# A change to a kernel

A Trainium2 kernel in Tile for eight cores. Each change is traced through the code before it is run; then its result is given, and at the end why.

## The inputs

From the reference program:

~~~python
kernel_name = 'mk_adaln_d1_jaxref_r4_33bfbf'
~~~

The reference program's inputs, by name, type and shape, before any split over the cores:

~~~text
L0_attn_x: bfloat16 [2, 2048, 512]
L0_attn_w_qkv: bfloat16 [1536, 512]
L0_attn_w_swiglu: bfloat16 [4096, 512]
L0_attn_w_out: bfloat16 [512, 2048]
L0_ffn_gate_w: bfloat16 [512, 8]
L0_ffn_w1: bfloat16 [8, 512, 256]
L0_ffn_b1: bfloat16 [8, 256]
L0_ffn_w2: bfloat16 [8, 256, 512]
L0_ffn_b2: bfloat16 [8, 512]
L0_ffn_shared_w1: bfloat16 [512, 512]
L0_ffn_shared_b1: bfloat16 [512]
L0_ffn_shared_w2: bfloat16 [512, 512]
L0_ffn_shared_b2: bfloat16 [512]
L0_c: bfloat16 [2, 512]
L0_wmod: bfloat16 [512, 3072]
~~~

## The kernel

This version passes the check below. Lines that stand in the diff are not repeated here, as marked.

~~~python
import numpy as np
import concourse.bass as bass
import concourse.tile as tile
from concourse import mybir
from concourse.masks import make_identity
from concourse.libnrt import PhysicalAddress, get_dma_mask_from_physical, logical_to_physical_core_id
from contextlib import ExitStack
BF = mybir.dt.bfloat16
F32 = mybir.dt.float32
AF = mybir.ActivationFunctionType
OP = mybir.AluOpType
EPS = 1.1920929e-07
GROUPS = [list(range(8))]
ALL = ("core_a", "core_b", "hbm")
def input_shard_spec():
    return {
        "L0_attn_x": ("core_a", ("core_b", "hbm"), None),
        "L0_attn_w_swiglu": (ALL, None),
        "L0_attn_w_out": (None, ALL),
        "L0_wmod": (None, ALL),
    }
def kernel(tc, ins, outs):
    nc = tc.nc
    out = outs[0]
    x = ins["L0_attn_x"][:]
    c = ins["L0_c"][:]
    w_qkv = ins["L0_attn_w_qkv"][:]
    w_sw = ins["L0_attn_w_swiglu"][:]
    w_out = ins["L0_attn_w_out"][:]
    wmod = ins["L0_wmod"][:]
    gate_w = ins["L0_ffn_gate_w"][:]
    w1 = ins["L0_ffn_w1"][:]
    b1 = ins["L0_ffn_b1"][:]
    w2 = ins["L0_ffn_w2"][:]
    b2 = ins["L0_ffn_b2"][:]
    sw1 = ins["L0_ffn_shared_w1"][:]
# ... lines 37 to 43 stand in the diff
        for r in range(8):
# ... lines 45 to 51 stand in the diff
        cp = st.enter_context(tc.tile_pool(name="const", bufs=1))
# ... lines 53 to 77 stand in the diff
        make_identity(nc, ident[:])
        ones = cp.tile([128, 128], BF, name="ones")
# ... lines 80 to 85 stand in the diff
        nc.gpsimd.affine_select(out=tri[:], in_=ones[:], compare_op=OP.is_ge, fill=0.0,
                                base=0, pattern=[[1, 128]], channel_multiplier=-1)
        identf = cp.tile([128, 128], F32, name="identf")
        warm = mm_tile(name="warm")
        def warm_pe(n):
            for _ in range(n):
                nc.tensor.matmul(warm[:], lhsT=zeros[:, 0:128], rhs=zeros[:], start=True, stop=True)
        def rsqrt(dst, src):
# ... lines 94 to 103 stand in the diff
        wsT = [cp.tile([128, 8, 4, 128], BF, name=f"wsT{i}", tag=f"A{i}") for i in range(4)]
        my_wo = [cp.tile([128, 512], BF, name=f"my_wo{j}") for j in range(2)]
        woT = [cp.tile([128, 8, 512], BF, name=f"woT{j}") for j in range(2)]
        mine = cp.tile([128, 8], F32, name="mine")
        every = cp.tile([128, 8, 8], F32, name="every")
        def ln_stats(mv, src):
            bs = wp.tile([128, 6], F32, name="bs", bufs=4)
            nc.vector.bn_stats(out=bs[:], in_=src)
            nc.vector.bn_aggr(out=mv, in_=bs[:])
        def ln_apply(dst_bf, src, mv, rs):
            nc.vector.tensor_scalar(out=dst_bf, in0=src, scalar1=mv[:, 0:1], scalar2=rs, op0=OP.subtract, op1=OP.mult)
        def layernorm_tile(src, dst_bf):
            mv = wp.tile([128, 2], F32, name="mv", bufs=4)
            ln_stats(mv[:], src)
            rs = wp.tile([128, 1], F32, name="rs", bufs=4)
            nc.vector.tensor_scalar(out=rs[:], in0=mv[:, 1:2], scalar1=1e-5, scalar2=None, op0=OP.add)
            rsqrt(rs[:], rs[:])
# ... lines 121 to 280 stand in the diff
        qps = []
        def q_proj(t):
# ... lines 283 to 289 stand in the diff
            q_norm(t)
        def q_sigmoid(t):
            th = wp.tile([128, 512], F32, name="th", tag="f32t", bufs=3)
            nc.scalar.activation(th[:], qps[t][:], AF.Tanh, scale=qst[:, t:t + 1])
# ... lines 294 to 343 stand in the diff
        brow = cp.tile([20, 128], BF, name="brow")
# ... lines 345 to 353 stand in the diff
        def load_moe():
            for dst in (sws[0:1, 0, 0, 0:1], w1s[0:1, 0, 0, 0:1], w1s[0:1, 4, 0, 0:1], sws[0:1, 1, 0, 0:1], w2s[0:1, 0, 0, 0:1], w2s[0:1, 4, 0, 0:1]):
                nc.gpsimd.memset(dst, 0.0)
            nc.sync.dma_start(sws[:, 0, :, :], sw1.rearrange("(k p) h -> p k h", p=128))
            for e in range(0, 8, 4):
                nc.sync.dma_start(w1s[:, e:e + 4, :, :].rearrange("p e k h -> p (e k) h"), w1[e:e + 4].rearrange("e (k p) h -> p (e k) h", p=128))
            nc.sync.dma_start(sws[:, 1, :, :], sw2.rearrange("(k p) h -> p k h", p=128))
            for e in range(0, 8, 4):
                nc.sync.dma_start(w2s[:, e:e + 4, :, :].rearrange("p e k h -> p (e k) h"), w2[e:e + 4].rearrange("e (k p) h -> p (e k) h", p=128))
        yT = cp.tile([128, 4, 512], BF, name="yT", tag="E")
        crs = cp.tile([128, 8, 8], F32, name="crs")
        crb = cp.tile([128, 8], F32, name="crb")
        car = cp.tile([128, 4, 2, 4], F32, name="car")
        def carries():
            nc.vector.tensor_tensor(out=crs[:], in0=every[:], in1=ctab[:, 0:8].unsqueeze(2).to_broadcast([128, 8, 8]), op=OP.mult)
            nc.vector.tensor_reduce(out=crb[:], in_=crs[:].rearrange("p r f -> p f r"), axis=mybir.AxisListType.X, op=OP.add)
            nc.vector.tensor_tensor(out=car[:].rearrange("p t i b -> p t (i b)"), in0=pre[:].rearrange("p t i b -> p t (i b)"),
                                    in1=crb[:].unsqueeze(1).to_broadcast([128, 4, 8]), op=OP.add)
        def cum(src, t):
            ps = mm_tile((128, 4, 128), name="cum")
# ... lines 374 to 404 stand in the diff
            for i in range(4):
                gps = mm_tile((128, 4, 128), name="gps2")
                ups = mm_tile((128, 4, 128), name="ups")
                for g0, ps in ((4, gps), (0, ups)):
                    for r in range(4):
                        for k in range(4):
                            nc.tensor.matmul(ps[:, r, :], lhsT=wsT[i][:, g0 + r, k, :], rhs=yT[:, k, tok], start=(k == 0), stop=(k == 3))
                sg = wp.tile([128, 4, 128], BF, name="silu", tag="bft", bufs=4)
                nc.scalar.activation(sg[:], gps[:], AF.Silu)
# ... lines 414 to 448 stand in the diff
            nc.vector.tensor_scalar(out=dd[:, 0:1], in0=m8[:, 0:1], scalar1=m8[:, 1:2], scalar2=0.5, op0=OP.subtract, op1=OP.mult)
            nc.scalar.activation(dd[:, 0:1], dd[:, 0:1], AF.Tanh)
            nc.vector.tensor_scalar(out=dd[:, 1:2], in0=dd[:, 0:1], scalar1=-0.5, scalar2=0.5, op0=OP.mult, op1=OP.add)
            nc.vector.tensor_scalar(out=dd[:, 0:1], in0=dd[:, 0:1], scalar1=0.5, scalar2=0.5, op0=OP.mult, op1=OP.add)
            ga = wp.tile([128, 8], F32, name="gaa")
            nc.vector.tensor_scalar(out=ga[:], in0=ls[:], scalar1=m8[:, 0:1], scalar2=dd[:, 0:1], op0=OP.is_equal, op1=OP.mult)
            gb = wp.tile([128, 8], F32, name="gbb")
            nc.vector.tensor_scalar(out=gb[:], in0=ls[:], scalar1=m8[:, 1:2], scalar2=dd[:, 1:2], op0=OP.is_equal, op1=OP.mult)
            nc.vector.tensor_tensor(out=gates[:, t, 0:8], in0=ga[:], in1=gb[:], op=OP.add)
        def gate_transpose(t):
            tp = tp_tile("tpg")
            nc.tensor.transpose(tp[0:9, 0, :], gates[:, t, :], ident[:])
            nc.vector.tensor_copy(gT[0:9, t * 128:(t + 1) * 128], tp[0:9, 0, :])
            if t % 2:
                h = t // 2
                nc.sync.dma_start(gt_d[h], gT[0:8, h * 256:(h + 1) * 256])
                nc.sync.dma_start(gbc[h][:], gt_d[h].unsqueeze(0).to_broadcast([128, 8, 256]))
# ... lines 466 to 497 stand in the diff
        router(1)
        outproj(2)
        hs = cp.tile([128, 20, 512], BF, name="hs", tag="B")
# ... lines 501 to 508 stand in the diff
                        nc.tensor.matmul(ps[:, j, :], lhsT=sws[:, 0, k, (j0 + j) * 128:(j0 + j + 1) * 128], rhs=h2T[:, k, hh], start=(k == 0), stop=(k == 3))
                for j in range(2):
                    nc.scalar.activation(hs[:, 16 + j0 + j, hh], ps[:, j, :], AF.Gelu, bias=bcol[:, 16 + j0 + j:17 + j0 + j])
        def expert1(e, h):
            hh = slice(h * 256, (h + 1) * 256)
            ps = mm_tile((128, 2, 256), name="m1")
            for j in range(2):
                for k in range(4):
                    nc.tensor.matmul(ps[:, j, :], lhsT=w1s[:, e, k, j * 128:(j + 1) * 128], rhs=h2T[:, k, hh], start=(k == 0), stop=(k == 3))
            gl = wp.tile([128, 2, 256], BF, name="gl", bufs=6)
            for j in range(2):
                nc.scalar.activation(gl[:, j, :], ps[:, j, :], AF.Gelu, bias=bcol[:, e * 2 + j:e * 2 + j + 1])
            nc.vector.tensor_tensor(out=hs[:, e * 2:e * 2 + 2, hh], in0=gl[:], in1=gbc[h][:, e:e + 1, :].to_broadcast([128, 2, 256]), op=OP.mult)
        shared1(0)
        outproj(3)
        h2_transpose(2)
        for e in range(8):
            expert1(e, 0)
            if e == 2:
                router(2)
            if e == 3:
# ... lines 530 to 539 stand in the diff
        pieces = [(0, 0, 512), (1, 0, 512), (2, 0, 256), (2, 256, 512), (3, 0, 256), (3, 256, 512)]
        gat = [cp.tile([128, 7, c1 - c0], BF, name=f"gat{i}", tag=f"A{i}" if i < 4 else ("K2", "K1")[i - 4]) for i, (t, c0, c1) in enumerate(pieces)]
        ov = out[:, :, :].rearrange("b (r t p) d -> t p (b r) d", r=4, t=4)
        with tc.collective(replica_groups=GROUPS, shared_outs=[g[:] for g in gat], sems=len(pieces)) as cc:
            for t, c0, c1 in pieces:
                ps = mm_tile((128, c1 - c0), name="m2")
                tok = slice(t * 128, (t + 1) * 128)
                nc.tensor.matmul(ps[:], lhsT=gT[:, tok], rhs=b2s[:, c0:c1], start=True, stop=False)
                for j in range(4):
                    nc.tensor.matmul(ps[:], lhsT=hs[:, 16 + j, tok], rhs=sws[:, 1, j, c0:c1], start=False, stop=False)
                for e in range(8):
# ... lines 551 to 557 stand in the diff
                phys = [logical_to_physical_core_id(base + r, arm.node_id_4) for r in range(8)]
                rank = arm.logical % 8
                me = int(arm) % 128
                if rank == 0:
                    cc.wait_entry_barrier(synchronizes=[g[:] for g in gat])
                    total = sum(bin(get_dma_mask_from_physical(p, me)).count("1") for p in phys[1:])
                    for i, (t, c0, c1) in enumerate(pieces):
                        nc.sync.dma_start(ov[t, :, 0, c0:c1], yo[:, t, c0:c1])
                        cc.wait_inc(cc.sems[i], total, acquire=[gat[i][:]])
                        nc.sync.dma_start(ov[t, :, 1:8, c0:c1], gat[i][:])
                else:
                    root = PhysicalAddress.from_phys(phys[0], node_id=arm.node_id_4)
                    mask = get_dma_mask_from_physical(me, phys[0])
                    for i, (t, c0, c1) in enumerate(pieces):
                        cc.remote_dma(gat[i][:, rank - 1, :], yo[:, t, c0:c1], remote_sem=cc.sems[i],
                                      pid=root.pnc, routing_id=root.rid, dma_engine_mask=mask)
~~~

## The check

Each version is built for the chip and then run in the instruction-level simulator with its race detector on. The run must end, and the outputs must be finite and agree with the reference within bounds. A version can fail by a data race, a semaphore race, a deadlock, NaN or inf, wrong values, a read of memory that it has not written, or a refusal by the build. The simulator fills memory that was never written with NaN and refuses most reads of bytes that still belong to an earlier tile. Tile gives a tile its slot at its first write; tiles of one tag take their slots in the order in which the code first writes them, while other ready work may be reordered; a deadlock over slots is found when the kernel is built. The race detector takes semaphore waits and drains, with what follows from them, as order. Queue order serves between TensorE's matmuls and transposes, except in the row-tile case below; on another engine it does not order a compute instruction's write after an earlier compute instruction's read, whatever the distance. It also counts as data races, when nothing orders them, two engines on one PSUM bank and 32-partition quadrant, reads included; two matmuls from different row tiles of one tiling mode into one bank and quadrant; and two Pool instructions in which different Q7 cores both read or both write the same 16 partitions, the cores being counted from each operand's start partition. A wait on an engine's compute instruction covers its earlier compute instructions. Most reads of SBUF or PSUM bytes last written under another tensor's name are refused, padding included.

## Change 1, to the kernel above

~~~diff
--- before.py
+++ after.py
@@ -37,7 +37,6 @@
     sb1 = ins["L0_ffn_shared_b1"][:]
     sw2 = ins["L0_ffn_shared_w2"][:]
     sb2 = ins["L0_ffn_shared_b2"][:]
-    pid = nc.sync.partition_id()
     tab = np.zeros((8, 128, 9), np.float32)
     for p in range(8):
         tab[p, :, 8] = p // 4
@@ -45,7 +44,7 @@
             if r // 4 == p // 4 and r < p:
                 tab[p, :, r] = 1.0
     tab_d = nc.inline_tensor(tab, name="core_tab")
-    gb_d = nc.dram_tensor("gate_rows", [8, 128], F32)
+    gb_d = nc.dram_tensor("gate_rows", [16, 128], F32)
     gt_d = nc.dram_tensor("expert_gates", [2, 8, 256], BF)
     with ExitStack() as st:
         st.enter_context(tc.manual_schedule(engines={mybir.EngineType.PE, mybir.EngineType.Pool, mybir.EngineType.DVE, mybir.EngineType.Activation, mybir.EngineType.SP}))
@@ -53,25 +52,30 @@
         wp = st.enter_context(tc.tile_pool(name="work", bufs=2))
         pp = st.enter_context(tc.tile_pool(name="psum", bufs=2, space=bass.MemoryType.PSUM))
         def mm_tile(shape=(128, 512), name="mm"):
-            return pp.tile(list(shape), F32, name=name, tag="mm", bufs=6)
+            return pp.tile(list(shape), F32, name=name, tag="mm", bufs=5)
         def tp_tile(name="tp"):
-            return pp.tile([128, 8, 128], BF, name=name, tag="tp", bufs=2)
+            return pp.tile([128, 4, 128], BF, name=name, tag="tp", bufs=3)
+        def small_tile(shape, name):
+            full = pp.tile([128, 32], F32, name=name, tag="tp", bufs=3)
+            return full
+        xs = cp.tile([128, 4, 512], BF, name="xs")
+        wk_nat = cp.tile([128, 4, 512], BF, name="wk_nat", tag="G")
         crow = cp.tile([2, 512], BF, name="crow")
         nc.scalar.dma_start(crow[:], c)
-        qn_kv = cp.tile([128, 512], BF, name="qn_kv")
-        qn_q = cp.tile([64, 512], BF, name="qn_q")
-        wq_v = w_qkv.rearrange("(t r c) d -> t r c d", t=3, r=8)
+        nc.sync.dma_start(xs[:, 0, :], x[0, 0:128, :])
         wm = cp.tile([128, 4, 384], BF, name="wm")
         nc.scalar.dma_start(wm[:], wmod.rearrange("(k p) n -> p k n", p=128))
-        for t in (1, 2):
-            nc.sync.dma_start(qn_kv[(t - 1) * 64:t * 64, :], wq_v[t, bass.ds(pid, 1), :, :].rearrange("o c d -> (o c) d"))
-        xs = cp.tile([128, 4, 512], BF, name="xs")
-        nc.scalar.dma_start(xs[:, 0, :], x[0, 0:128, :])
+        nc.sync.dma_start(xs[:, 1, :], x[0, 128:256, :])
+        nc.sync.dma_start(wk_nat[:], w_qkv[512:1024, :].rearrange("(a p) d -> p a d", p=128))
+        pid = nc.sync.partition_id()
         ctab = cp.tile([128, 9], F32, name="ctab")
         nc.sync.dma_start(ctab[:], tab_d[bass.ds(pid, 1), :, :].rearrange("o a b -> (o a) b"))
-        for t in range(1, 4):
+        qn = cp.tile([128, 512], BF, name="qn")
+        wq_v = w_qkv.rearrange("(t r c) d -> t r c d", t=3, r=8)
+        for i, t in enumerate((2, 0)):
+            nc.sync.dma_start(qn[i * 64:(i + 1) * 64, :], wq_v[t, bass.ds(pid, 1), :, :].rearrange("o c d -> (o c) d"))
+        for t in range(2, 4):
             nc.sync.dma_start(xs[:, t, :], x[0, t * 128:(t + 1) * 128, :])
-        nc.sync.dma_start(qn_q[:], wq_v[0, bass.ds(pid, 1), :, :].rearrange("o c d -> (o c) d"))
         sw_nat = cp.tile([128, 4, 512], BF, name="sw_nat", tag="S")
         wo_nat = cp.tile([128, 4, 256], BF, name="wo_nat")
         ident = cp.tile([128, 128], BF, name="ident")
@@ -80,6 +84,8 @@
         nc.vector.memset(ones[:], 1.0)
         zeros = cp.tile([128, 512], BF, name="zeros")
         nc.vector.memset(zeros[:], 0.0)
+        onef = cp.tile([128, 1], F32, name="onef")
+        nc.vector.memset(onef[:], 1.0)
         mhalf = cp.tile([128, 1], F32, name="mhalf")
         nc.vector.memset(mhalf[:], -0.5)
         tri = cp.tile([128, 128], BF, name="tri")
@@ -94,10 +100,9 @@
             nc.gpsimd.tensor_tensor(out=dst, in0=src, in1=mhalf[:].to_broadcast([128, src.shape[1]]), op=OP.pow)
         mymod = cp.tile([128, 6], F32, name="mymod")
         everym = cp.tile([128, 8, 6], F32, name="everym")
-        my_k = cp.tile([128, 4, 64], BF, name="my_k")
         my_v = cp.tile([128, 4, 64], BF, name="my_v")
         my_q = cp.tile([128, 4, 64], BF, name="my_q")
-        wkT = cp.tile([128, 8, 4, 64], BF, name="wkT", tag="K0")
+        wkT = cp.tile([128, 4, 512], BF, name="wkT", tag="K0")
         wvT = cp.tile([128, 8, 4, 64], BF, name="wvT", tag="K1")
         wqT = cp.tile([128, 8, 4, 64], BF, name="wqT", tag="K2")
         my_ws = [cp.tile([128, 4, 128], BF, name=f"my_ws{i}") for i in range(4)]
@@ -121,160 +126,181 @@
             ln_apply(dst_bf, src, mv, rs[:])
         modc = cp.tile([128, 24], F32, name="modc")
         hT = cp.tile([128, 4, 512], BF, name="hT")
-        def transpose_mod(xn, t, ln, dstT, eng):
+        def x_transpose(xn):
             tp = tp_tile("tpx")
             for d in range(4):
                 nc.tensor.transpose(tp[:, d, :], xn[:, d * 128:(d + 1) * 128], ident[:])
+            return tp
+        def modulate(tp, t, ln, dstT, on_act):
             sh, scl = 12 * ln, 12 * ln + 4
             for d in range(4):
                 dst = dstT[:, d, t * 128:(t + 1) * 128]
-                if eng == 0:
+                if d in on_act:
+                    nc.scalar.activation(dst, tp[:, d, :], AF.Identity,
+                                         scale=modc[:, scl + d:scl + d + 1], bias=modc[:, sh + d:sh + d + 1])
+                else:
                     nc.vector.tensor_scalar(out=dst, in0=tp[:, d, :], scalar1=modc[:, scl + d:scl + d + 1],
                                             scalar2=modc[:, sh + d:sh + d + 1], op0=OP.mult, op1=OP.add)
-                else:
-                    nc.scalar.activation(dst, tp[:, d, :], AF.Identity,
-                                         scale=modc[:, scl + d:scl + d + 1], bias=modc[:, sh + d:sh + d + 1])
         cs = ExitStack()
-        cc = cs.enter_context(tc.collective(replica_groups=GROUPS, shared_outs=[everym[:], wkT[:], wvT[:], wqT[:], *[w[:] for w in wsT], *[w[:] for w in woT], every[:]], sems=11))
+        cc = cs.enter_context(tc.collective(replica_groups=GROUPS, shared_outs=[everym[:], wvT[:], wqT[:], *[w[:] for w in wsT], *[w[:] for w in woT], every[:]], sems=10))
         sems = list(cc.sems)
         def send(dst, src, pat):
             s = sems.pop(0)
             inc = cc.remote_dma_broadcast_einops(dst, src, remote_sem=s, repeat=pat)
             cc.wait_inc(s, inc, acquire=[dst])
-        cps = mm_tile((128, 8), "cps")
+        cps = small_tile((128, 8), "cps")
         warm_pe(2)
         for k in range(4):
             nc.tensor.matmul(cps[:, 2 * k:2 * k + 2], lhsT=crow[:, k * 128:(k + 1) * 128], rhs=ident[0:2, 0:2], start=True, stop=True)
         ce = cp.tile([128, 8], F32, name="ce")
-        nc.scalar.activation(ce[:], cps[:], AF.Exp, scale=-1.0)
+        nc.scalar.activation(ce[:], cps[:, 0:8], AF.Exp, scale=-1.0)
         nc.vector.tensor_scalar(out=ce[:], in0=ce[:], scalar1=1.0, scalar2=None, op0=OP.add)
         nc.vector.reciprocal(ce[:], ce[:])
         sc = cp.tile([128, 4, 2], BF, name="sc")
-        nc.vector.tensor_tensor(out=sc[:].rearrange("p a b -> p (a b)"), in0=cps[:], in1=ce[:], op=OP.mult)
-        mps = mm_tile((128, 3, 2), "mps")
-        warm_pe(3)
+        nc.vector.tensor_tensor(out=sc[:].rearrange("p a b -> p (a b)"), in0=cps[:, 0:8], in1=ce[:], op=OP.mult)
+        mps = small_tile((128, 6), "mps")
+        warm_pe(2)
         for i in range(3):
             for k in range(4):
-                nc.tensor.matmul(mps[:, i, :], lhsT=wm[:, k, i * 128:(i + 1) * 128], rhs=sc[:, k, :], start=(k == 0), stop=(k == 3))
-        nc.scalar.activation(mymod[:].rearrange("p (b i) -> p i b", i=3), mps[:], AF.Copy)
-        send(everym[:], mymod[:], "R p f -> S p R f")
-        warm_pe(1)
+                nc.tensor.matmul(mps[:, 2 * i:2 * i + 2], lhsT=wm[:, k, i * 128:(i + 1) * 128], rhs=sc[:, k, :], start=(k == 0), stop=(k == 3))
         mv1 = cp.tile([128, 4, 2], F32, name="mv1")
         rs1 = cp.tile([128, 4], F32, name="rs1")
+        bs0 = wp.tile([128, 6], F32, name="bs", bufs=4)
+        nc.vector.bn_stats(out=bs0[:], in_=xs[:, 0, :])
+        nc.vector.tensor_copy(mymod[:, 0:3], mps[:, 0:6:2])
+        nc.vector.tensor_tensor(out=mymod[:, 3:6], in0=mps[:, 1:6:2], in1=mymod[:, 0:3], op=OP.subtract)
+        nc.vector.bn_aggr(out=mv1[:, 0, :], in_=bs0[:])
+        nc.vector.tensor_scalar(out=rs1[:, 0:1], in0=mv1[:, 0:1, 1], scalar1=1e-5, scalar2=None, op0=OP.add)
+        send(everym[:], mymod[:], "R p f -> S p R f")
+        rsqrt(rs1[:, 0:1], rs1[:, 0:1])
+        warm_pe(3)
         xns = []
         def ln1_stats(t0, t1):
             for t in range(t0, t1):
                 ln_stats(mv1[:, t, :], xs[:, t, :])
             nc.vector.tensor_scalar(out=rs1[:, t0:t1], in0=mv1[:, t0:t1, 1], scalar1=1e-5, scalar2=None, op0=OP.add)
         def ln1_apply(t):
-            xn = wp.tile([128, 512], BF, name="xn", bufs=4)
+            xn = wp.tile([128, 512], BF, name="xn", bufs=6)
             ln_apply(xn[:], xs[:, t, :], mv1[:, t, :], rs1[:, t:t + 1])
             xns.append(xn)
         def send_w(dst, src):
             send(dst[:].rearrange("p r k c -> p r (k c)"), src[:].rearrange("p k c -> p (k c)"), "R p f -> S p R f")
-        tp = tp_tile("tpk")
-        for d in range(4):
-            nc.tensor.transpose(tp[:, d, :], qn_kv[:, d * 128:(d + 1) * 128], ident[:])
-        ln1_stats(0, 1)
-        nc.vector.tensor_copy(my_k[:], tp[:, 0:4, 0:64])
-        send_w(wkT, my_k)
-        rsqrt(rs1[:, 0:1], rs1[:, 0:1])
-        nc.vector.tensor_copy(my_v[:], tp[:, 0:4, 64:128])
-        send_w(wvT, my_v)
-        warm_pe(3)
+        hsq = cp.tile([128, 4, 512], BF, name="hsq", tag="E")
+        def h_sq(t):
+            tok = slice(t * 128, (t + 1) * 128)
+            nc.gpsimd.tensor_tensor(out=hsq[:, :, tok], in0=hT[:, :, tok], in1=hT[:, :, tok], op=OP.mult)
+        def ws_transpose(i, eng):
+            tp = tp_tile("tps")
+            for d in range(4):
+                nc.tensor.transpose(tp[:, d, :], sw_nat[:, i, d * 128:(d + 1) * 128], ident[:])
+            if eng == 0:
+                nc.vector.tensor_copy(my_ws[i][:], tp[:])
+            else:
+                nc.scalar.activation(my_ws[i][:], tp[:], AF.Copy)
+        ln1_apply(0)
+        ln1_stats(1, 2)
+        rsqrt(rs1[:, 1:2], rs1[:, 1:2])
+        tx0 = x_transpose(xns[0])
+        for a in range(0, 4, 2):
+            kp = pp.tile([128, 2, 4, 128], BF, name="kp", tag="mm", bufs=5)
+            for b in range(2):
+                for d in range(4):
+                    nc.tensor.transpose(kp[:, b, d, :], wk_nat[:, a + b, d * 128:(d + 1) * 128], ident[:])
+            nc.scalar.activation(wkT[:, :, a * 128:(a + 1) * 128], kp[:, 0], AF.Copy)
+            nc.vector.tensor_copy(wkT[:, :, (a + 1) * 128:(a + 2) * 128], kp[:, 1])
+        ln1_apply(1)
+        tx1 = x_transpose(xns[1])
         tp = tp_tile("tpq")
         for d in range(4):
-            nc.tensor.transpose(tp[:, d, 0:64], qn_q[:, d * 128:(d + 1) * 128], ident[0:64, 0:64])
-        nc.scalar.activation(my_q[:], tp[:, 0:4, 0:64], AF.Copy, scale=-1.0)
-        warm_pe(1)
-        ln1_stats(1, 2)
-        ln1_apply(0)
-        rsqrt(rs1[:, 1:2], rs1[:, 1:2])
-        send_w(wqT, my_q)
-        for dst in (sw_nat[0:1, 0, 0:1], wo_nat[0:1, 0, 0:1]):
-            nc.gpsimd.memset(dst, 0.0)
-        nc.sync.dma_start(sw_nat[:], w_sw.rearrange("(a p) d -> p a d", p=128))
-        nc.sync.dma_start(wo_nat[:], w_out.rearrange("(a p) f -> p a f", p=128))
-        mdif = cp.tile([128, 24], F32, name="mdif")
-        mdv = mdif[:].rearrange("p (r i) -> p r i", i=3)
-        nc.vector.tensor_tensor(out=mdv, in0=everym[:, :, 3:6], in1=everym[:, :, 0:3], op=OP.subtract)
-        nc.vector.scalar_tensor_tensor(out=modc[:].rearrange("p (r i) -> p r i", i=3), in0=mdv, scalar=ctab[:, 8:9],
+            nc.tensor.transpose(tp[:, d, :], qn[:, d * 128:(d + 1) * 128], ident[:])
+        nc.vector.scalar_tensor_tensor(out=modc[:].rearrange("p (r i) -> p r i", i=3), in0=everym[:, :, 3:6], scalar=ctab[:, 8:9],
                                        in1=everym[:, :, 0:3], op0=OP.mult, op1=OP.add)
         mod2 = modc[:].rearrange("p (l a) -> p l a", l=2)
         nc.vector.tensor_scalar(out=mod2[:, :, 4:8], in0=mod2[:, :, 4:8], scalar1=1.0, scalar2=None, op0=OP.add)
-        hsq = cp.tile([128, 4, 512], BF, name="hsq", tag="E")
-        def h_sq(t):
-            tok = slice(t * 128, (t + 1) * 128)
-            nc.vector.tensor_tensor(out=hsq[:, :, tok], in0=hT[:, :, tok], in1=hT[:, :, tok], op=OP.mult)
-        def ws_transpose(i):
-            tp = tp_tile("tps")
-            for d in range(4):
-                nc.tensor.transpose(tp[:, d, :], sw_nat[:, i, d * 128:(d + 1) * 128], ident[:])
-            nc.vector.tensor_copy(my_ws[i][:], tp[:, 0:4, :])
-        ln1_apply(1)
-        transpose_mod(xns[0], 0, 0, hT, 0)
-        transpose_mod(xns[1], 1, 0, hT, 1)
-        warm_pe(1)
+        nc.scalar.activation(my_v[:], tp[:, :, 0:64], AF.Copy)
+        send_w(wvT, my_v)
+        modulate(tx0, 0, 0, hT, (2, 3))
         h_sq(0)
-        ln1_stats(2, 3)
-        rsqrt(rs1[:, 2:3], rs1[:, 2:3])
-        ln1_stats(3, 4)
-        rsqrt(rs1[:, 3:4], rs1[:, 3:4])
-        ln1_apply(2)
+        nc.scalar.activation(my_q[:], tp[:, :, 64:128], AF.Copy, scale=-1.0)
+        nc.gpsimd.memset(sw_nat[0:1, 0, 0:1], 0.0)
+        nc.sync.dma_start(sw_nat[:], w_sw.rearrange("(a p) d -> p a d", p=128))
+        send_w(wqT, my_q)
+        modulate(tx1, 1, 0, hT, (2, 3))
+        h_sq(1)
         epsq = cp.tile([128, 4], F32, name="epsq")
         kst = cp.tile([128, 4, 2], F32, name="kst")
         qst = cp.tile([128, 4], F32, name="qst")
         ssqs = cp.tile([128, 8], F32, name="ssqs")
         w_sb = cp.tile([128, 4, 512], BF, name="w_sb", tag="F")
         wv_sb = cp.tile([128, 4, 512], BF, name="wv_sb", tag="G")
-        eq_sb = cp.tile([128, 4, 512], BF, name="eq_sb", tag="S")
+        eq_sb = cp.tile([128, 4, 512], BF, name="eq_sb")
         def proj(part, t):
             ps = mm_tile(name="qkv")
             for d in range(4):
-                rhs = (wqT, wkT, wvT)[part][:, :, d, :]
-                nc.tensor.matmul(ps[:].rearrange("p (a b) -> p a b", a=8), lhsT=hT[:, d, t * 128:(t + 1) * 128], rhs=rhs,
-                                 start=(d == 0), stop=(d == 3))
+                if part == 1:
+                    nc.tensor.matmul(ps[:], lhsT=hT[:, d, t * 128:(t + 1) * 128], rhs=wkT[:, d, :], start=(d == 0), stop=(d == 3))
+                else:
+                    nc.tensor.matmul(ps[:].rearrange("p (a b) -> p a b", a=8), lhsT=hT[:, d, t * 128:(t + 1) * 128],
+                                     rhs=(wqT if part == 0 else wvT)[:, :, d, :], start=(d == 0), stop=(d == 3))
             return ps
         def sum_sq(ps, idx):
             junk = wp.tile([128, 512], BF, name="junk", tag="bft", bufs=4)
             nc.scalar.activation(junk[:], ps[:], AF.Square, scale=512.0 ** -0.5, accum_out=ssqs[:, idx:idx + 1])
         kps = []
-        msp = mm_tile((128, 4), "msp")
         def k_exp(t):
             nc.scalar.activation(w_sb[:, t, :], kps[t][:], AF.Exp, scale=kst[:, t, 1:2])
         def k_mm(t):
             kps.append(proj(1, t))
+        def k_ms(t):
+            msp = small_tile((128, 1), "msp")
+            for d in range(4):
+                nc.tensor.matmul(msp[:, 0:1], lhsT=hsq[:, d, t * 128:(t + 1) * 128], rhs=ones[:, 0:1], start=(d == 0), stop=(d == 3))
+            sum_sq(kps[t], t)
+            nc.vector.tensor_scalar(out=kst[:, t, 0:1], in0=msp[:, 0:1], scalar1=1.0 / 512, scalar2=EPS, op0=OP.mult, op1=OP.add)
+            nc.vector.tensor_scalar(out=epsq[:, t:t + 1], in0=kst[:, t, 0:1], scalar1=EPS, scalar2=None, op0=OP.mult)
         def k_st(t):
-            for d in range(4):
-                nc.tensor.matmul(msp[:, t:t + 1], lhsT=hsq[:, d, t * 128:(t + 1) * 128], rhs=ones[:, 0:1], start=(d == 0), stop=(d == 3))
-            nc.vector.tensor_scalar(out=kst[:, t, 0:1], in0=msp[:, t:t + 1], scalar1=1.0 / 512, scalar2=EPS, op0=OP.mult, op1=OP.add)
-            nc.vector.tensor_scalar(out=epsq[:, t:t + 1], in0=kst[:, t, 0:1], scalar1=EPS, scalar2=None, op0=OP.mult)
-            sum_sq(kps[t], t)
             nc.vector.tensor_tensor(out=kst[:, t, 1:2], in0=ssqs[:, t:t + 1], in1=epsq[:, t:t + 1], op=OP.add)
             rsqrt(kst[:, t, :], kst[:, t, :])
+        def v_proj(t):
+            ps = proj(2, t)
+            nc.vector.scalar_tensor_tensor(out=wv_sb[:, t, :], in0=ps[:], scalar=kst[:, t, 0:1], in1=w_sb[:, t, :], op0=OP.mult, op1=OP.mult)
         k_mm(0)
-        h_sq(1)
-        transpose_mod(xns[2], 2, 0, hT, 0)
+        ln1_stats(2, 3)
+        rsqrt(rs1[:, 2:3], rs1[:, 2:3])
+        k_ms(0)
+        ln1_apply(2)
+        k_st(0)
         k_mm(1)
-        ln1_apply(3)
-        k_st(0)
+        tx2 = x_transpose(xns[2])
+        k_ms(1)
+        modulate(tx2, 2, 0, hT, (2, 3))
         h_sq(2)
-        transpose_mod(xns[3], 3, 0, hT, 0)
-        k_mm(2)
+        ln1_stats(3, 4)
+        rsqrt(rs1[:, 3:4], rs1[:, 3:4])
         k_st(1)
         k_exp(0)
+        k_mm(2)
+        ln1_apply(3)
+        k_ms(2)
+        tx3 = x_transpose(xns[3])
+        modulate(tx3, 3, 0, hT, (2, 3))
         h_sq(3)
-        ws_transpose(0)
-        send_w(wsT[0], my_ws[0])
-        k_mm(3)
         k_st(2)
         k_exp(1)
-        ws_transpose(1)
+        k_mm(3)
+        k_ms(3)
+        ws_transpose(0, 1)
+        send_w(wsT[0], my_ws[0])
+        k_exp(2)
+        k_st(3)
+        v_proj(0)
+        ws_transpose(1, 1)
         send_w(wsT[1], my_ws[1])
-        k_st(3)
-        k_exp(2)
+        v_proj(1)
         k_exp(3)
-        tot = mm_tile((128, 2, 4, 4), "tot")
+        v_proj(2)
+        v_proj(3)
+        tot = small_tile((128, 2, 4, 4), "tot")[:].rearrange("p (i b t) -> p i b t", i=2, b=4)
         def totals(i, src, t):
             for b in range(4):
                 nc.tensor.matmul(tot[:, i, b, t:t + 1], lhsT=src[:, t, b * 128:(b + 1) * 128], rhs=ones[:, 0:1], start=True, stop=True)
@@ -283,7 +309,9 @@
             qps.append(proj(0, t))
         def q_norm(t):
             sum_sq(qps[t], 4 + t)
-            nc.vector.tensor_scalar(out=qst[:, t:t + 1], in0=ssqs[:, 4 + t:5 + t], scalar1=epsq[:, t:t + 1], scalar2=4.0 if t else 1.0, op0=OP.add, op1=OP.mult)
+            q_scale(t)
+        def q_scale(t):
+            nc.vector.tensor_scalar(out=qst[:, t:t + 1], in0=ssqs[:, 4 + t:5 + t], scalar1=epsq[:, t:t + 1], scalar2=1.0 if t < 2 else 4.0, op0=OP.add, op1=OP.mult)
             rsqrt(qst[:, t:t + 1], qst[:, t:t + 1])
         def q_stats(t):
             q_proj(t)
@@ -294,50 +322,35 @@
             nc.gpsimd.tensor_scalar(out=eq_sb[:, t, :], in0=th[:], scalar1=-0.5, scalar2=0.5, op0=OP.mult, op1=OP.add)
         def q_exp(t):
             nc.scalar.activation(eq_sb[:, t, :], qps[t][:], AF.Exp, scale=qst[:, t:t + 1])
-        gB = cp.tile([128, 2, 512], F32, name="gB")
-        gcol = cp.tile([128, 2, 4], F32, name="gcol")
-        gabs = cp.tile([128, 2, 4], F32, name="gabs")
-        grow = cp.tile([8, 128], F32, name="grow")
-        gsrc = mod2[:, :, 8:12]
-        nc.vector.scalar_tensor_tensor(out=gabs[:], in0=gsrc, scalar=-1.0, in1=gsrc, op0=OP.mult, op1=OP.max)
-        nc.vector.tensor_scalar(out=gabs[:], in0=gabs[:], scalar1=0.25, scalar2=2.0, op0=OP.max, op1=OP.mult)
-        nc.vector.tensor_scalar(out=gcol[:], in0=gsrc, scalar1=0.0, scalar2=0.5, op0=OP.is_ge, op1=OP.subtract)
-        nc.vector.tensor_tensor(out=gcol[:], in0=gcol[:], in1=gabs[:], op=OP.mult)
-        nc.vector.tensor_copy(identf[:], ident[:])
         for t in range(4):
-            ps = proj(2, t)
-            nc.vector.scalar_tensor_tensor(out=wv_sb[:, t, :], in0=ps[:], scalar=kst[:, t, 0:1], in1=w_sb[:, t, :], op0=OP.mult, op1=OP.mult)
-            if t < 2:
-                ws_transpose(t + 2)
-                if t == 0:
-                    send_w(wsT[2], my_ws[2])
+            totals(0, w_sb, t)
         q_proj(0)
-        gps = mm_tile((8, 128), "gps")
-        nc.tensor.matmul(gps[:], lhsT=gcol[:].rearrange("p a b -> p (a b)"), rhs=identf[:], start=True, stop=True)
-        nc.vector.tensor_copy(grow[:], gps[:])
-        nc.sync.dma_start(gb_d[:, :], grow[:])
-        nc.sync.dma_start(gB[:].rearrange("p l (a b) -> p (l a) b", a=4), gb_d[:, :].unsqueeze(0).to_broadcast([128, 8, 128]))
-        for i, src in ((0, w_sb), (1, wv_sb)):
-            for t in range(4):
-                totals(i, src, t)
-        nc.vector.tensor_reduce(out=mine[:], in_=tot[:].rearrange("p i b t -> p (i b) t"), axis=mybir.AxisListType.X, op=OP.add)
+        for t in range(4):
+            totals(1, wv_sb, t)
+        mine_in = tot.rearrange("p i b t -> p (i b) t")
+        nc.vector.tensor_reduce(out=mine[:], in_=mine_in, axis=mybir.AxisListType.X, op=OP.add)
         send(every[:], mine[:], "R p f -> S p R f")
         q_norm(0)
-        send_w(wsT[3], my_ws[3])
         q_exp(0)
         q_proj(1)
         tots = cp.tile([128, 2, 4, 4], F32, name="tots")
-        nc.vector.tensor_copy(tots[:], tot[:])
+        nc.vector.tensor_copy(tots[:], tot)
         pre = cp.tile([128, 4, 2, 4], F32, name="pre")
         nc.vector.memset(pre[:, 0], 0.0)
         nc.vector.memset(pre[:, 0, 0], 1e-6)
         for t in range(3):
             nc.vector.tensor_tensor(out=pre[:, t + 1], in0=pre[:, t], in1=tots[:, :, :, t], op=OP.add)
+        ws_transpose(2, 0)
+        send_w(wsT[2], my_ws[2])
+        q_norm(1)
+        q_exp(1)
+        nc.gpsimd.memset(wo_nat[0:1, 0, 0:1], 0.0)
+        nc.sync.dma_start(wo_nat[:], w_out.rearrange("(a p) f -> p a f", p=128))
         def wo_transpose(j):
             tp = tp_tile("tpo")
             for d in range(4):
                 nc.tensor.transpose(tp[:, d, :], wo_nat[:, d, j * 128:(j + 1) * 128], ident[:])
-            nc.scalar.activation(my_wo[j][:].rearrange("p (a b) -> p a b", a=4), tp[:, 0:4, :], AF.Copy)
+            nc.scalar.activation(my_wo[j][:].rearrange("p (a b) -> p a b", a=4), tp[:], AF.Copy)
             send(woT[j][:], my_wo[j][:], "R p f -> S p R f")
         gw = cp.tile([128, 4, 8], BF, name="gw")
         nc.sync.dma_start(gw[:], gate_w.rearrange("(k p) e -> p k e", p=128))
@@ -345,9 +358,6 @@
         nc.sync.dma_start(brow[0:16, :], b1.rearrange("e (a b) -> (e a) b", a=2))
         nc.sync.dma_start(brow[16:20, :], sb1.rearrange("(a b) -> a b", a=4))
         b2s = cp.tile([128, 512], BF, name="b2s")
-        nc.gpsimd.memset(b2s[:], 0.0)
-        nc.sync.dma_start(b2s[0:8, :], b2)
-        nc.sync.dma_start(b2s[8:9, :], sb2.rearrange("(o d) -> o d", o=1))
         sws = cp.tile([128, 2, 4, 512], BF, name="sws")
         w1s = cp.tile([128, 8, 4, 256], BF, name="w1s")
         w2s = cp.tile([128, 8, 2, 512], BF, name="w2s")
@@ -374,31 +384,36 @@
             for b in range(4):
                 nc.tensor.matmul(ps[:, b, :], lhsT=src[:, t, b * 128:(b + 1) * 128], rhs=tri[:], start=True, stop=True)
             return ps
-        dens = [None] * 4
+        dens = {}
         def new_den(t):
-            dens[t] = wp.tile([128, 4, 128], F32, name="dens", bufs=2)
+            dens[t] = [wp.tile([128, 2, 128], F32, name="dens", bufs=4) for _ in range(2)]
+        def den(t, b):
+            return dens[t][b // 2][:, b % 2, :]
         def eq_transpose(t):
             tp = tp_tile("tpe")
             for b in range(4):
                 nc.tensor.transpose(tp[:, b, :], eq_sb[:, t, b * 128:(b + 1) * 128], ident[:])
             return tp
         def y_den(ps, t, b):
-            nc.vector.scalar_tensor_tensor(out=dens[t][:, b, :], in0=ps[:, b, :], scalar=car[:, t, 0, b:b + 1], in1=dens[t][:, b, :], op0=OP.add, op1=OP.mult)
+            nc.vector.scalar_tensor_tensor(out=den(t, b), in0=ps[:, b, :], scalar=car[:, t, 0, b:b + 1], in1=den(t, b), op0=OP.add, op1=OP.mult)
+        def y_inv(t, h):
+            nc.scalar.activation(dens[t][h][:], dens[t][h][:], AF.Abs_reciprocal_sqrt)
+            nc.scalar.activation(dens[t][h][:], dens[t][h][:], AF.Square)
         def y_num(ps, t, b, out):
-            nc.vector.scalar_tensor_tensor(out=out, in0=ps[:, b, :], scalar=car[:, t, 1, b:b + 1], in1=dens[t][:, b, :], op0=OP.add, op1=OP.mult)
+            nc.vector.scalar_tensor_tensor(out=out, in0=ps[:, b, :], scalar=car[:, t, 1, b:b + 1], in1=den(t, b), op0=OP.add, op1=OP.mult)
         late = {}
         def y_piece(tb):
             t, b = tb
             if b == 0:
                 cw, cv = cum(w_sb, t), cum(wv_sb, t)
                 new_den(t)
+                for bb in range(4):
+                    nc.scalar.activation(den(t, bb), cw[:, bb, :], AF.Identity, bias=car[:, t, 0, bb:bb + 1])
                 late[t] = cv, eq_transpose(t)
-                for bb in range(4):
-                    nc.scalar.activation(dens[t][:, bb, :], cw[:, bb, :], AF.Identity, bias=car[:, t, 0, bb:bb + 1])
-            nc.vector.reciprocal(dens[t][:, b, :], dens[t][:, b, :])
-            y_num(late[t][0], t, b, dens[t][:, b, :])
-            if b == 3:
-                nc.vector.tensor_tensor(out=yT[:, :, t * 128:(t + 1) * 128], in0=dens[t][:], in1=late[t][1][:, 0:4, :], op=OP.mult)
+            nc.vector.reciprocal(den(t, b), den(t, b))
+            y_num(late[t][0], t, b, den(t, b))
+            if b % 2:
+                nc.vector.tensor_tensor(out=yT[:, b - 1:b + 1, t * 128:(t + 1) * 128], in0=dens[t][b // 2][:], in1=late[t][1][:, b - 1:b + 1, :], op=OP.mult)
         act = cp.tile([128, 16, 512], BF, name="act", tag="B")
         def swiglu(t, hooks={}):
             tok = slice(t * 128, (t + 1) * 128)
@@ -414,35 +429,66 @@
                 nc.vector.tensor_tensor(out=act[:, i:16:4, tok], in0=ups[:], in1=sg[:], op=OP.mult)
                 for fn, a in hooks.get(i, ()):
                     fn(a)
-        x2 = cp.tile([128, 4, 512], F32, name="x2", tag="H")
+        x2 = cp.tile([128, 4, 512], F32, name="x2")
         h2T = cp.tile([128, 4, 512], BF, name="h2T", tag="F")
         gates = cp.tile([128, 4, 9], BF, name="gates")
         gT = cp.tile([128, 512], BF, name="gT")
-        nc.gpsimd.memset(gT[:], 0.0)
         gbc = [cp.tile([128, 8, 256], BF, name=f"gbc{h}", tag=f"K{h}") for h in range(2)]
         nc.vector.memset(gates[:], 1.0)
         xn2 = [None] * 4
         def outproj(t):
             ps = mm_tile(name="ops")
             tok = slice(t * 128, (t + 1) * 128)
-            for d in range(4):
-                nc.tensor.matmul(ps[:, d * 128:(d + 1) * 128], lhsT=hT[:, d, tok], rhs=ident[:], start=(d == 0), stop=False)
             for f in range(16):
-                nc.tensor.matmul(ps[:], lhsT=act[:, f, tok], rhs=woT[f % 2][:, f // 2, :], start=False, stop=(f == 15))
-            nc.vector.tensor_tensor(out=x2[:, t, :], in0=ps[:], in1=gB[:, 0, :], op=OP.mult)
-            nc.vector.tensor_tensor(out=x2[:, t, :], in0=x2[:, t, :], in1=xs[:, t, :], op=OP.add)
-            xn = wp.tile([128, 512], BF, name="xn", bufs=4)
+                nc.tensor.matmul(ps[:], lhsT=act[:, f, tok], rhs=woT[f % 2][:, f // 2, :], start=(f == 0), stop=(f == 15))
+            tm = wp.tile([128, 512], F32, name="tm", tag="f32t", bufs=3)
+            nc.vector.tensor_tensor(out=tm[:], in0=ps[:], in1=gB[:, 0:4, :].rearrange("p a b -> p (a b)"), op=OP.mult)
+            nc.vector.tensor_tensor(out=x2[:, t, :], in0=tm[:], in1=x2[:, t, :], op=OP.add)
+            xn = wp.tile([128, 512], BF, name="xn", bufs=6)
             layernorm_tile(x2[:, t, :], xn[:])
             xn2[t] = xn
+        gB = cp.tile([128, 16, 128], F32, name="gB")
+        gcol = cp.tile([128, 4, 4], F32, name="gcol")
+        gabs = cp.tile([128, 2, 4], F32, name="gabs")
+        grow = cp.tile([16, 128], F32, name="grow")
+        def gate_rows(_):
+            nc.vector.tensor_copy(identf[:], ident[:])
+            gsrc = mod2[:, :, 8:12]
+            nc.vector.scalar_tensor_tensor(out=gabs[:], in0=gsrc, scalar=-1.0, in1=gsrc, op0=OP.mult, op1=OP.max)
+            nc.vector.tensor_scalar(out=gabs[:], in0=gabs[:], scalar1=0.25, scalar2=2.0, op0=OP.max, op1=OP.mult)
+            nc.vector.tensor_scalar(out=gcol[:, 0:2, :], in0=gsrc, scalar1=0.0, scalar2=0.5, op0=OP.is_ge, op1=OP.subtract)
+            nc.vector.tensor_tensor(out=gcol[:, 0:2, :], in0=gcol[:, 0:2, :], in1=gabs[:], op=OP.mult)
+            nc.vector.tensor_tensor(out=gcol[:, 2, :], in0=gcol[:, 0, :], in1=modc[:, 4:8], op=OP.mult)
+            nc.vector.tensor_tensor(out=gcol[:, 3, :], in0=gcol[:, 0, :], in1=modc[:, 0:4], op=OP.mult)
+        def gate_spread(_):
+            gps = mm_tile((16, 128), "gps")
+            nc.tensor.matmul(gps[:], lhsT=gcol[:].rearrange("p a b -> p (a b)"), rhs=identf[:], start=True, stop=True)
+            nc.vector.tensor_copy(grow[:], gps[:])
+            nc.sync.dma_start(gb_d[:, :], grow[:])
+            nc.sync.dma_start(gB[:], gb_d[:, :].unsqueeze(0).to_broadcast([128, 16, 128]))
+        def residual(t):
+            g = gB[:].rearrange("p (l a) b -> p l (a b)", l=4)
+            nc.gpsimd.tensor_tensor(out=x2[:, t, :], in0=xns[t][:], in1=g[:, 2, :], op=OP.mult)
+            nc.gpsimd.tensor_tensor(out=x2[:, t, :], in0=x2[:, t, :], in1=g[:, 3, :], op=OP.add)
+            nc.gpsimd.tensor_tensor(out=x2[:, t, :], in0=x2[:, t, :], in1=xs[:, t, :], op=OP.add)
+        bcol = cp.tile([128, 20], F32, name="bcol")
+        def bias_cols(_):
+            bps = tp_tile("bps")
+            nc.tensor.transpose(bps[:, 0, 0:20], brow[:], ident[0:20, 0:20])
+            nc.vector.tensor_copy(bcol[:], bps[:, 0, 0:20])
+            for dst in (b2s, gT):
+                nc.gpsimd.memset(dst[:], 0.0)
+            nc.sync.dma_start(b2s[0:8, :], b2)
+            nc.sync.dma_start(b2s[8:9, :], sb2.rearrange("(o d) -> o d", o=1))
         def h2_transpose(t):
-            transpose_mod(xn2[t], t, 1, h2T, 1)
+            modulate(x_transpose(xn2[t]), t, 1, h2T, range(4) if t < 3 else ())
         def router(t):
             tok = slice(t * 128, (t + 1) * 128)
-            lg = mm_tile((128, 8), "lg")
+            lg = small_tile((128, 8), "lg")
             for d in range(4):
-                nc.tensor.matmul(lg[:], lhsT=h2T[:, d, tok], rhs=gw[:, d, :], start=(d == 0), stop=(d == 3))
+                nc.tensor.matmul(lg[:, 0:8], lhsT=h2T[:, d, tok], rhs=gw[:, d, :], start=(d == 0), stop=(d == 3))
             ls = wp.tile([128, 8], F32, name="ls")
-            nc.vector.tensor_copy(ls[:], lg[:])
+            nc.vector.tensor_copy(ls[:], lg[:, 0:8])
             m8 = wp.tile([128, 8], F32, name="m8")
             nc.vector.max(out=m8[:], in_=ls[:])
             dd = wp.tile([128, 2], F32, name="dd")
@@ -466,32 +512,47 @@
         cw, cv = cum(w_sb, 0), cum(wv_sb, 0)
         new_den(0)
         tp = eq_transpose(0)
-        nc.vector.tensor_scalar(out=dens[0][:], in0=tp[:, 0:4, :], scalar1=1.0, scalar2=None, op0=OP.add)
-        q_norm(1)
+        for h in range(2):
+            nc.vector.tensor_scalar(out=dens[0][h][:], in0=tp[:, 2 * h:2 * h + 2, :], scalar1=1.0, scalar2=None, op0=OP.add)
+        cw1, cv1 = cum(w_sb, 1), cum(wv_sb, 1)
         q_proj(2)
+        tp = eq_transpose(1)
+        new_den(1)
+        for h in range(2):
+            nc.scalar.activation(dens[1][h][:], tp[:, 2 * h:2 * h + 2, :], AF.Identity, bias=onef[:])
+        ajunk = cp.tile([128, 1], F32, name="ajunk")
+        nc.scalar.activation(ajunk[:], onef[:], AF.Abs_reciprocal_sqrt)
+        sum_sq(qps[2], 6)
         q_proj(3)
+        ws_transpose(3, 1)
+        send_w(wsT[3], my_ws[3])
         carries()
+        for h in range(2):
+            for b in (2 * h, 2 * h + 1):
+                y_den(cw, 0, b)
+            y_inv(0, h)
+        for h in range(2):
+            for b in (2 * h, 2 * h + 1):
+                y_den(cw1, 1, b)
+            y_inv(1, h)
+            for b in (2 * h, 2 * h + 1):
+                y_num(cv, 0, b, yT[:, b, 0:128])
         for b in range(4):
-            y_den(cw, 0, b)
-        nc.scalar.activation(dens[0][:], dens[0][:], AF.Abs_reciprocal_sqrt)
-        nc.scalar.activation(dens[0][:], dens[0][:], AF.Square)
-        for b in range(4):
-            y_num(cv, 0, b, yT[:, b, 0:128])
-        def q_late(t):
-            if t > 1:
-                q_norm(t)
-            q_sigmoid(t)
-        bps = tp_tile("bps")
-        nc.tensor.transpose(bps[:, 0, 0:20], brow[:], ident[0:20, 0:20])
-        bcol = cp.tile([128, 20], F32, name="bcol")
-        nc.vector.tensor_copy(bcol[:], bps[:, 0, 0:20])
+            y_num(cv1, 1, b, yT[:, b, 128:256])
+        q_scale(2)
+        q_norm(3)
+        nc.scalar.activation(ajunk[:], onef[:], AF.Silu)
+        q_sigmoid(2)
+        q_sigmoid(3)
         yp = lambda t, *bs: [(y_piece, (t, b)) for b in bs]
-        swiglu(0, {0: [(q_late, 1), (q_late, 2)], 1: [*yp(1, 0, 1), (wo_transpose, 0)], 2: [*yp(1, 2, 3), (wo_transpose, 1)], 3: [(q_late, 3)]})
+        swiglu(0, {0: [(gate_rows, 0), (gate_spread, 0)], 1: [*yp(2, 0, 1), (wo_transpose, 0)], 2: [*yp(2, 2, 3), (wo_transpose, 1)], 3: [(bias_cols, 0)]})
         cs.close()
         load_moe()
-        swiglu(1, {i: yp(2, i) for i in range(4)})
+        for t in range(4):
+            residual(t)
+        swiglu(1, {i: yp(3, i) for i in range(4)})
         outproj(0)
-        swiglu(2, {0: yp(3, 0), 1: yp(3, 1), 2: [(h2_transpose, 0), *yp(3, 2)], 3: yp(3, 3)})
+        swiglu(2, {2: [(h2_transpose, 0)]})
         router(0)
         outproj(1)
         swiglu(3, {0: [(gate_transpose, 0)], 2: [(h2_transpose, 1)]})
@@ -501,8 +562,9 @@
         def shared1(h):
             hh = slice(h * 256, (h + 1) * 256)
             for j0 in range(0, 4, 2):
-                if h == 0 and j0 == 2:
-                    gate_transpose(1)
+                if j0 == 2:
+                    for t in ((1,), (2, 3))[h]:
+                        gate_transpose(t)
                 ps = mm_tile((128, 2, 256), name="m1")
                 for j in range(2):
                     for k in range(4):
@@ -530,10 +592,7 @@
                 h2_transpose(3)
             if e == 6:
                 router(3)
-            if e == 7:
-                gate_transpose(2)
         shared1(1)
-        gate_transpose(3)
         for e in range(8):
             expert1(e, 1)
         yo = cp.tile([128, 4, 512], BF, name="yo", tag="G")
@@ -551,7 +610,7 @@
                     for j in range(2):
                         nc.tensor.matmul(ps[:], lhsT=hs[:, e * 2 + j, tok], rhs=w2s[:, e, j, c0:c1], start=False, stop=(e == 7 and j == 1))
                 tm = wp.tile([128, c1 - c0], F32, name="tm", tag="f32t", bufs=3)
-                nc.vector.tensor_tensor(out=tm[:], in0=ps[:], in1=gB[:, 1, c0:c1], op=OP.mult)
+                nc.vector.tensor_tensor(out=tm[:], in0=ps[:], in1=gB[:, 4:8, :].rearrange("p a b -> p (a b)")[:, c0:c1], op=OP.mult)
                 nc.vector.tensor_tensor(out=yo[:, t, c0:c1], in0=tm[:], in1=x2[:, t, c0:c1], op=OP.add)
             for arm in tc.SwitchCoreId([mybir.EngineType.Pool, mybir.EngineType.SP]):
                 base = arm.logical - arm.logical % 8
~~~

### Trace

1. Hunks in order.
- `pid` is read later; `gb_d` grows to 16 rows.
- PSUM tags: `mm` 6 to 5 slots, `tp` 2 to 3 slots. `small_tile` joins `tp`; `kp` joins `mm`.
- Loads: `wk_nat` (tag G) takes all K rows; `qn` replaces `qn_kv` and `qn_q`; `onef` is new; `my_k` goes; `wkT` is local.
- `transpose_mod` is split. The collective has 10 semaphores and no `wkT`. `mymod[:, 3:6]` now holds a difference.
- `xn` goes to 6 buffers; `h_sq` moves to Pool; `eq_sb` leaves tag S.
- `k_ms`, `v_proj` and `q_scale` are new; totals, q and cum are reordered.
- `dens` becomes 4 half tiles. `gB` becomes [128,16,128] fp32. `residual` replaces the identity matmuls.
- Bias columns, gate transposes, the `swiglu` hooks and the final `gB` slice move.

2. PSUM size. 5 + 3 = 8 banks. `kp` is 2·4·128·2 = 2048 bytes, one bank. The `tp` tile is 1024 bytes and the small tile 128, each padded to a bank. This fits exactly.

3. Semaphores. The sends are everym, wvT, wqT, wsT0, wsT1, every, wsT2, wsT3, woT0, woT1: ten pops against `sems=10`. The wait on `wkT` goes with its broadcast, and `wkT` is now written by ACT and DVE copies that `k_mm` follows by data dependence.

4. `tp` slots, three of them. cps, mps, tx0 fill them. tx1 takes cps's, whose readers `ce` and `sc` come earlier. tpq takes mps's, read by `mymod`. msp0 follows `modulate(tx0...)`, tx2 follows `modulate(tx1...)`, and msp1 follows the `my_v`/`my_q` copies. At the end `tot` takes a freed one; ws2, eq0, eq1 and ws3 each have earlier readers. Later eq2 stays live from hook 1 to hook 2 beside one `tpo` tile: two of three.

5. `mm` slots, five. warm, kp, kp, k0, k1 fill them; k2 takes warm's after the last `warm_pe(3)`; k3 and v0 take kp's; v1 follows `k_exp(0)`, v2 `k_exp(1)`, v3 `k_exp(2)`. At the cum stage cw, cv, cw1, cv1 and q2 occupy all five, so `q_proj(3)` needs one that is released only by `y_den(cw, 0, b)`, later in the text. Is that a cycle? PE stops at `q_proj(3)`, and ACT stops at the `my_ws[3]` copy behind it. DVE goes on: `carries()` needs `every`, `pre` and `ctab`, and `send(every...)` precedes `send_w(wsT[3]...)`. The four `y_den` calls read `cw`, `car` and `dens[0]`, the last written by DVE itself. None needs ACT's `y_inv`. Thus cw is freed and PE resumes: a stall, with no cycle in the printed lines.

6. PSUM bank sharing. `kp[:, 0]` goes to ACT and `kp[:, 1]` to DVE from one bank; the Trainium skill's PSUM page makes even two concurrent reads a collision. Each pair lies within one tile, and Tile serializes two engines on one bank of one tensor. `modulate` is covered likewise.

7. Values. `mps` column 2i+b gives `mymod[:, 0:3]` for batch 0, and 3:6 the difference; `modc` is difference·`ctab[:, 8:9]` + base, as before. Only one PSUM input is used in each of these DVE instructions. The old residual (hT + attn)·gate + xs becomes attn·gate + (xn·gate·scale + gate·shift + xs); `gcol` rows 2 and 3 hold those products, taken after scale had 1.0 added. Rows 4:8 of `gB` are the second gate, as the last multiply slices.

8. q factors. Tiles 0 and 1 use 1.0 and Exp, with `dens` = 1 + e^-q. Tiles 2 and 3 use 4.0, which halves the argument for Tanh, giving sigmoid(q) through -0.5 and 0.5. Their `y_piece` multiplies by it. The two forms agree.

9. First writes. `onef`, `bcol`, `b2s` and `gT` are written before use; `bias_cols` runs in `swiglu(0)`. xn: four `xns` live until `residual`, `outproj(0)` and `(1)` take the other two, and `outproj(2)` takes a freed one. `gate_transpose(3)` in `shared1(1)` follows `router(3)` at e == 6, and precedes `expert1(e, 1)`.

10. SBUF growth: `eq_sb` +4096, `gB` +4096, xn +2048, `qn` -1024, `my_k` -512. That is about +8.5 KiB, so the total has to be added in bytes per partition. First the const pool:
- xs 4096, G 4096, crow 1024, wm 3072, qn 1024, sw_nat 4096, wo_nat 2048: 19456.
- ident, ones, tri 768, identf 512, zeros 1024, my_v and my_q 1024: 22784.
- K0 to K2 12288, my_ws 4096, A0 to A3 32768, my_wo 2048, woT 16384: 90368.
- hT, E, F 12288, eq_sb 4096, B (`hs`, 20·512·2) 20480, x2 8192, gB 8192: 143616.
- sws 8192, w1s 16384, w2s 16384, b2s 1024, gT 1024, brow 256, grow 512: 187392.
- Small tiles padded to 32 bytes, about 2048: 189440.

11. Work pool: xn 6·1024, bft 4·1024, f32t 3·2048, dens 4·1024 and gl 6·1024 give 26624; bs, mv, rs, ls, m8, gaa, gbb and dd about 704. Sum 27328, total 216768 bytes.

12. What is the limit? The Trainium skill's SBUF page gives 224 KiB active less 16 KiB of descriptor scratch, about 208 KiB or 212992 bytes. The total is over by 3776. The version before comes to roughly 208064 by the same count, which fits and agrees with its passing. Could tags overlap? Every sharing in the const pool is written as an explicit tag; `eq_sb` lost tag S, and x2's H was shared with nothing. The overflow exceeds all the padded small tiles, so padding cannot explain it.

13. Weighing. Slots, semaphores, values and bank order close. The SBUF total does not: two pools open for the whole kernel ask for about 211.7 KiB of about 208. This would be met at build time, on every schedule. The remaining doubt is the exact size of the reserve. The forecast is a build refusal for space.

Verdict before the run: the build refuses it (chance of passing: 38 in 100).

### Result

The version was refused by the build.

~~~text
ValueError: Not enough space for pool "work" with 26.6875 kb per partition, max_allocated=0 in MemoryType.SB. There was 22.84375 kb per partition left
Pool allocated at kernel.py:60
~~~

## Trying a fix

Steps 10 to 12 found this. The pool "work" needs 26.6875 KiB and 22.84375 are left, so 3936 bytes are missing. `eq_sb`, taken off tag S, costs 4096. Tag K0 can hold it: `wkT` dies at `k_mm(3)`, and `gbc[0]` starts after `swiglu(1)`.

~~~diff
--- before.py
+++ after.py
@@ -234,5 +234,5 @@
         w_sb = cp.tile([128, 4, 512], BF, name="w_sb", tag="F")
         wv_sb = cp.tile([128, 4, 512], BF, name="wv_sb", tag="G")
-        eq_sb = cp.tile([128, 4, 512], BF, name="eq_sb")
+        eq_sb = cp.tile([128, 4, 512], BF, name="eq_sb", tag="K0")
         def proj(part, t):
             ps = mm_tile(name="qkv")
~~~

All three K0 tiles take 4096 bytes, so "work" finds 26.84375 KiB and 160 bytes remain. First writes keep the order `wkT`, `eq_sb` at `q_exp(0)`, `gbc[0]` in `gate_transpose(1)`; each earlier tile's last reader is already issued, and `wkT` is no longer a remote destination. The margin is thin but exact. The remaining risk is a race or slot fault elsewhere that the refusal hid; the PSUM orders traced appear sound. Chance of passing: 77 in 100.

The patched version passed the check.

The pass confirms that 4096 bytes recovered are enough and that the refusal hid no second fault that the check finds; it was not run on a chip. The patch cures the fault and gives up no part of the change. `q_exp(0)` already follows `q_proj(0)`, which PE issues after `k_mm(3)`, so sharing K0 adds no order there. `sw_nat` on tag B, before `act`, would likely save as much (not run).

## Why change 1 failed

Deciding rule: all SBUF pools open together, each tag counted at its largest tile times its `bufs`, must fit one partition's budget. The message reports that "work" needs more than the space left, and the Trainium skill's SBUF page gives about 208 KiB as the budget. Before the change, `eq_sb` shared S with `sw_nat`, `gB` was half its present size and xn had four buffers, which kept these lines within it.

On a chip. The build refuses this version, so no program exists and nothing reaches a chip.

The trace in hindsight. The forecast of a refusal for space was right, and steps 10 to 12 decided it. Step 11's sum for the work pool is exact. Step 12's shortfall of 3776 is 160 bytes below the reported one, which printed lines do not explain; it rested on 212992 as the limit. The result shows that step 13's doubt about the size of the reserve did not decide the case; the message does not give that size. The trace named no second fault, and the patched version bears out the closings on slots, semaphores and values in the simulator.

To carry over. When a change enlarges a tile, moves one out of a shared tag or raises a `bufs` count, add up every tag at its largest tile times its `bufs`, over all SBUF pools open together, against about 208 KiB per partition.
